# Sign scratch moved to SBUF in bf16, two PSUM buffers for the scaled quarter, and a new column order for the feature loads and the block transpose

A Trainium2 kernel in raw Bass, reviewed for correctness before it was run.

## The reference

~~~python
import numpy as np
import jax
import jax.numpy as jnp
def _softmax(x, axis=-1):
    return jax.nn.softmax(x, axis=axis)
def _gelu(x):
    return jax.nn.gelu(x, approximate=True)
def _silu(x):
    return jax.nn.silu(x)
def _sigmoid(x):
    return jax.nn.sigmoid(x)
def _layernorm(x, axis=-1, eps=1e-05):
    m = jnp.mean(x, axis=axis, keepdims=True)
    v = jnp.var(x, axis=axis, keepdims=True)
    return (x - m) / jnp.sqrt(v + eps)
def _scatter_add(tgt, idx, src, axis=0):
    return tgt.at[idx].add(src)
def _segment_sum(src, seg, n):
    return jax.ops.segment_sum(src, seg, n)
kernel_name = 'mk_adj_resnorm_d1_adj_r2_c579a3'
def setup_inputs(seed: int=0):
    np.random.seed(seed)
    _w = jnp.asarray
    def _rec_inputs():
        import jax
        import jax.numpy as jnp
        _gk = jax.random.key(seed)
        x = -0.0002928 + 1 * jax.random.normal(jax.random.fold_in(_gk, 1), (4096, 256), jnp.float32)
        _a = jax.random.bernoulli(jax.random.fold_in(_gk, 2), 0.00195312, (4096, 4096))
        _a = jnp.logical_or(_a, jnp.swapaxes(_a, -1, -2))
        _a = jnp.logical_or(_a, jnp.eye(4096, dtype=bool))
        _af = _a.astype(jnp.float32)
        _af = _af * jax.random.uniform(jax.random.fold_in(_gk, 3), (4096, 4096), jnp.float32, 0.05, 5.41998)
        adj = _af
        return (x, adj)
    x, adj = _rec_inputs()
    def _L0_gnn_setup():
        import jax, jax.numpy as jnp
        import numpy as np
        N = 4096
        D = 256
        EPS = 1e-12
        key = jax.random.key(seed)
        k1, k2 = jax.random.split(key)
        cur = jax.random.normal(k1, (N, D), dtype=jnp.float32)
        incidence_m = jax.random.normal(k2, (N, N), dtype=jnp.float32)
        return {'cur': cur, 'incidence_m': incidence_m}
    _L0_gnn_all = _L0_gnn_setup()
    _L0_gnn_in = {k: v for k, v in _L0_gnn_all.items() if k in ()}
    del _L0_gnn_all
    return {'x': x, 'adj': adj}
def reference(x, adj):
    import jax
    import jax.numpy as jnp
    def _L0_gnn_ref(cur, incidence_m):
        import jax, jax.numpy as jnp
        import numpy as np
        N = 4096
        D = 256
        EPS = 1e-12
        mask = incidence_m > 0
        head = jax.lax.stop_gradient(mask.astype(incidence_m.dtype))
        head = head / jnp.maximum(jnp.sqrt(jnp.sum(head * head, axis=-1, keepdims=True)), EPS)
        inc = incidence_m + head
        edge_fea = inc @ cur
        edge_degree = jnp.sum(inc, axis=-1, keepdims=True)
        return edge_fea / edge_degree
    x = _layernorm(x + _L0_gnn_ref(x, adj), axis=-1)
    return x
_drawn_inputs = setup_inputs
def setup_inputs(seed=0):
    import zlib
    import numpy as np
    out = dict(_drawn_inputs(seed))
    spreads = {}
    factors = {}
    for name, (base, spread) in spreads.items():
        noise = np.random.default_rng([zlib.crc32(name.encode()), seed]).standard_normal(out[name].shape)
        drawn = base * np.exp(spread * noise) if base else spread * noise
        out[name] = jnp.asarray(drawn.astype(out[name].dtype))
    for name, factor in factors.items():
        out[name] = (out[name] * factor).astype(out[name].dtype)
    return out
~~~

## The kernel before

This version failed with a data race:

~~~text
PsumBankConflict: PSUM bank conflict (core 0): Activation WRITE(scaled0) and the earlier DVE READ(scaled0) both use PSUM bank 2, partitions 0-31, and nothing orders them: the earlier instruction is DVE instruction #3 and engine Activation is only synchronized with DVE instructions through #2. Two engines may not access one 2048-byte PSUM bank within the same 32-partition quadrant at the same time, reads included and whether or not their bytes overlap (here partitions 0-127 on DVE and 0-127 on Activation): the bank is one single-ported RAM per partition and the hardware does not arbitrate. On trn2 the NEFF runs to completion and NRT reports TRAINIUM_NC_ERROR_TYPE_PSUM_COLLISION (NRT_EXEC_COMPLETED_WITH_ERR, code 1004), a colliding read can return corrupted data and a colliding Activation or DVE write is mostly dropped; measured for every pairing of a PE write, an Activation read or write and a DVE read or write in one block, clean across quadrants and across banks. Order the two with a semaphore wait, or put them on different banks. (neuron-cc's scheduler fences such pairs, in a pass concourse does not run; Tile serializes the accesses to each PSUM bank.)
[cut]
~~~

~~~python
import concourse.bass as bass
from concourse import mybir
from contextlib import ExitStack
def gnn_resnorm_kernel(nc: bass.Bass, x: bass.AP, adj: bass.AP, out: bass.AP):
    fp32 = mybir.dt.float32
    fp32r = mybir.dt.float32r
    bf16 = mybir.dt.bfloat16
    ALU = mybir.AluOpType
    ACT = mybir.ActivationFunctionType
    P = 128
    N, D = x.shape
    TILES = N // P
    SQ = 32
    G = P // SQ
    COLS = N // G
    B = COLS // SQ
    NATIVE = 6
    SPLIT = B - NATIVE
    EPS = 1e-5
    SIGN_SCALE = 2.0 ** 60
    SIGN_BIAS = -2.0 ** -90
    FOUR_DMAS = 16 * G
    PORT_ORDER = [0, 2, 1, 3]
    adj_v = adj.rearrange("(t q r) (g c) -> t g r q c", q=G, r=SQ, g=G)
    x_v = x.rearrange("(g b j) d -> g j b d", g=G, j=SQ)
    x_rows = x.rearrange("(t p) d -> t p d", p=P)
    out_rows = out.rearrange("(t p) d -> t p d", p=P)
    ctx = ExitStack()
    with ctx:
        def sb(name, shape, dt):
            return ctx.enter_context(nc.sbuf_tensor(name, shape, dt))
        def pb(name, shape, dt):
            return ctx.enter_context(nc.psum_tensor(name, shape, dt))
        def sem(name):
            return ctx.enter_context(nc.semaphore(name))
        raw = sb("raw", [P, 2, G, COLS], fp32)
        inc = sb("inc", [P, G, COLS], fp32)
        incT = sb("incT", [P, 2, B, G, SQ], fp32)
        x_split = sb("x_split", [P, SPLIT, 2, D], fp32r)
        x_native = sb("x_native", [P, NATIVE, D], fp32)
        inc_split0 = sb("inc_split0", [P, 2, SPLIT, G, SQ], fp32r)
        with nc.sbuf_tensor("x_stage", [P, SPLIT, D], fp32) as x_stage:
            pass
        inc_split1 = sb("inc_split1", [P, 2, SPLIT, G, SQ], fp32r)
        inc_split = [inc_split0, inc_split1]
        rows = sb("rows", [P, 7, D], fp32)
        xres = rows[:, 0:2, :]
        y_main = rows[:, 2, :]
        y = rows[:, 3:5, :]
        result = rows[:, 5:7, :]
        sign_out = pb("sign_out", [P, COLS], fp32)
        part_sums = sb("part_sums", [P, 2, 2, G], fp32)
        count = sb("count", [P, 2, G], fp32)
        norm = sb("norm", [P, 2, G], fp32)
        half = sb("half", [P, G], fp32)
        minus_half = sb("minus_half", [P, 1], fp32)
        sign_bias = sb("sign_bias", [P, 1], fp32)
        table_load = sb("table_load", [P, 1], fp32)
        quad_sum = sb("quad_sum", [P, P], fp32)
        own_quarter = sb("own_quarter", [P, G], fp32)
        deg_pick = sb("deg_pick", [P, G], fp32)
        deg = sb("deg", [P, 1], fp32)
        rdeg = sb("rdeg", [P, 1], fp32)
        stats = sb("stats", [P, 6], fp32)
        stats_seen = sb("stats_seen", [P, 1], fp32)
        mean_var = sb("mean_var", [P, 2, 2], fp32)
        var_eps = sb("var_eps", [P, 2], fp32)
        rstd = sb("rstd", [P, 2], fp32)
        scaled = [pb(f"scaled{i}", [P, COLS], fp32) for i in range(1)]*2
        edge = [pb(f"edge{i}", [P, 512], fp32) for i in range(2)]
        sums = [pb(f"sums{i}", [P, 512], fp32) for i in range(2)]
        first_sums = [sums[0], sums[1], edge[0], edge[1]]
        raw_in = [[sem(f"raw_in{s}{k}") for k in range(G)] for s in range(2)]
        x_in = [sem(f"x_in{i}") for i in range(4)]
        x_native_in = sem("x_native_in")
        x_hi_by_act = sem("x_hi_by_act")
        x_lo_by_pool = sem("x_lo_by_pool")
        x_lo_by_dve = sem("x_lo_by_dve")
        xres_in = [sem(f"xres_in{s}") for s in range(2)]
        consts_ready = sem("consts_ready")
        const_step = sem("const_step")
        signs_ready = sem("signs_ready")
        first_summed = sem("first_summed")
        first_count = sem("first_count")
        first_norm = sem("first_norm")
        summed = sem("summed")
        count_ready = sem("count_ready")
        norm_ready = sem("norm_ready")
        scaled_ready = sem("scaled_ready")
        inc_ready = sem("inc_ready")
        incT_ready = sem("incT_ready")
        hi_by_act = sem("hi_by_act")
        hi_by_pool = sem("hi_by_pool")
        lo_by_pool = sem("lo_by_pool")
        native_done = sem("native_done")
        edge_ready = sem("edge_ready")
        dve_step = sem("dve_step")
        y_ready = sem("y_ready")
        var_ready = sem("var_ready")
        rstd_ready = sem("rstd_ready")
        result_ready = sem("result_ready")
        stored = [sem(f"stored{s}") for s in range(2)]
        block = ctx.enter_context(nc.Block())
        PAIRS = TILES // 2
        FIRST_SPLIT = 2
        X_AT = [0, 7, 14, 20, SPLIT]
        X_LO_POOL = [0, 1]
        X_LO_DVE = [2, 3]
        ACT_HI = [0, 3]
        POOL_HI = [1, 2]
        def x_part(c, h):
            return x_split[:, X_AT[c]:X_AT[c + 1], h, :]
        def x_staged(c):
            return x_stage[:, X_AT[c]:X_AT[c + 1], :]
        def hi_of(s, q):
            return inc_split[s][:, 0, :, q, :]
        def lo_of(s, q):
            return inc_split[s][:, 1, :, q, :]
        def steps_to(t):
            return 5 * t - FIRST_SPLIT if t >= FIRST_SPLIT else 4 * t
        def load_piece(eng, t, s, k, g):
            eng.dma_start(raw[SQ * g:SQ * (g + 1), s, k, :], adj_v[t, g, :, k, :]).then_inc(raw_in[s][k], 16)
        @block.sync
        def _(sp):
            def load_quarter(t, s, k, reuse):
                if reuse:
                    sp.wait_ge(inc_ready, G * t - 2 * G + k + 1)
                for g in PORT_ORDER:
                    load_piece(sp, t, s, k, g)
            def load_residual(t, s, reuse):
                if reuse:
                    sp.wait_ge(y_ready, t - 1)
                sp.dma_start(xres[:, s, :], x_rows[t]).then_inc(xres_in[s], 16)
            def store(t, s):
                sp.wait_ge(result_ready, t + 1)
                sp.dma_start(out_rows[t], result[:, s, :]).then_inc(stored[s], 16)
            for k in range(G):
                for g in (0, 1):
                    load_piece(sp, 0, 0, k, g)
            for g in PORT_ORDER:
                sp.dma_start(x_native[SQ * g:SQ * (g + 1), :, :], x_v[g, :, SPLIT:B, :]).then_inc(x_native_in, 16)
            for k in range(G):
                load_quarter(1, 1, k, False)
            for c in range(4):
                for g in PORT_ORDER:
                    sp.dma_start(x_stage[SQ * g:SQ * (g + 1), X_AT[c]:X_AT[c + 1], :],
                                 x_v[g, :, X_AT[c]:X_AT[c + 1], :]).then_inc(x_in[c], 16)
            for s in range(2):
                load_residual(s, s, False)
            for s in range(2):
                for k in range(G):
                    load_quarter(2 + s, s, k, True)
            with sp.Fori(2, PAIRS) as u:
                for s in range(2):
                    t = 2 * u + s
                    for k in range(G):
                        load_quarter(t, s, k, True)
                    store(t - 4, s)
                    load_residual(t - 2, s, True)
            for s in range(2):
                store(TILES - 4 + s, s)
                load_residual(TILES - 2 + s, s, True)
            for s in range(2):
                store(TILES - 2 + s, s)
            for s in range(2):
                sp.wait_ge(stored[s], 16 * PAIRS)
        @block.scalar
        def _(act):
            def sign_quarter(t, s, u, q, first=False, reuse=True):
                act.wait_ge(raw_in[s][q], (u + 1) * FOUR_DMAS)
                if not first:
                    act.wait_ge(signs_ready, G * t + q)
                if q == 0 and reuse:
                    act.wait_ge(summed, t - 2)
                nc.scalar.activation(sign_out[:, :], raw[:, s, q, :], ACT.Sign, scale=SIGN_SCALE,
                                     bias=sign_bias[:, 0:1], accum_out=part_sums[:, s, 1, q:q + 1]).then_inc(signs_ready, 1)
            def scale_quarter(t, s, q, first=False):
                if first:
                    act.wait_ge(first_norm, q + 1)
                elif q == 0:
                    act.wait_ge(norm_ready, t)
                if not first or q >= 2:
                    act.wait_ge(inc_ready, G * t + q - 1)
                nc.scalar.mul(scaled[q % 2][:, :], raw[:, s, q, :], norm[:, s, q:q + 1]).then_inc(scaled_ready, 1)
            def round_quarter(t, s, q, reuse=True, staged=False):
                if reuse:
                    act.wait_ge(edge_ready, t - 1)
                if staged:
                    act.wait_ge(x_lo_by_pool, len(X_LO_POOL))
                    act.wait_ge(x_lo_by_dve, len(X_LO_DVE))
                act.wait_ge(incT_ready, G * t + q + 1)
                nc.scalar.copy(hi_of(s, q), incT[:, s, 0:SPLIT, q, :]).then_inc(hi_by_act, 1)
            def split_x_hi(c):
                act.wait_ge(x_in[c], FOUR_DMAS)
                nc.scalar.copy(x_part(c, 0), x_staged(c)).then_inc(x_hi_by_act, 1)
            def tile(t, s, u, signs1=True, signs2=True, reuse=True, staged=False):
                scale_quarter(t, s, 2)
                if signs1:
                    sign_quarter(t + 1, 1 - s, u + s, 2)
                    sign_quarter(t + 1, 1 - s, u + s, 3)
                round_quarter(t, s, 0, reuse, staged)
                scale_quarter(t, s, 3)
                if signs2:
                    sign_quarter(t + 2, s, u + 1, 0)
                if signs1:
                    scale_quarter(t + 1, 1 - s, 0)
                if signs2:
                    sign_quarter(t + 2, s, u + 1, 1)
                if signs1:
                    scale_quarter(t + 1, 1 - s, 1)
                round_quarter(t, s, 3, reuse, staged)
            for k in range(G):
                for g in (2, 3):
                    load_piece(act, 0, 0, k, g)
            act.wait_ge(consts_ready, 1)
            nc.scalar.activation(table_load[:, :], sign_bias[:, :], ACT.Sign)
            sign_quarter(0, 0, 0, 0, first=True, reuse=False)
            sign_quarter(0, 0, 0, 1, reuse=False)
            scale_quarter(0, 0, 0, first=True)
            sign_quarter(0, 0, 0, 2, reuse=False)
            scale_quarter(0, 0, 1, first=True)
            sign_quarter(0, 0, 0, 3, reuse=False)
            scale_quarter(0, 0, 2, first=True)
            scale_quarter(0, 0, 3, first=True)
            for q in range(G):
                sign_quarter(1, 1, 0, q, reuse=False)
            for q in range(G):
                scale_quarter(1, 1, q)
            for c in range(4):
                split_x_hi(c)
            for q in range(G):
                sign_quarter(2, 0, 1, q, reuse=False)
            scale_quarter(2, 0, 0)
            scale_quarter(2, 0, 1)
            sign_quarter(3, 1, 1, 0)
            sign_quarter(3, 1, 1, 1)
            tile(2, 0, 1, reuse=False)
            tile(3, 1, 1, staged=True)
            with act.Fori(2, PAIRS - 1) as u:
                tile(2 * u, 0, u)
                tile(2 * u + 1, 1, u)
            tile(TILES - 2, 0, PAIRS - 1, signs2=False)
            tile(TILES - 1, 1, PAIRS - 1, signs1=False, signs2=False)
        @block.gpsimd
        def _(pool):
            nc.gpsimd.memset(quad_sum[:, :], 0.0).then_inc(const_step, 1)
            nc.gpsimd.memset(half[:, :], 0.5)
            nc.gpsimd.memset(minus_half[:, :], -0.5)
            nc.gpsimd.memset(sign_bias[:, :], SIGN_BIAS)
            nc.gpsimd.memset(own_quarter[:, :], 0.0).then_inc(const_step, 1)
            pool.wait_ge(const_step, 2)
            for g in range(G):
                v = quad_sum[:, :].rearrange("p (g j) -> p g j", g=G)
                nc.gpsimd.affine_select(out=v, in_=v, compare_op=ALU.not_equal, fill=0.5, base=-SQ * g,
                                        pattern=[[0, G], [-1, SQ]], channel_multiplier=1).then_inc(const_step, 1)
                pool.wait_ge(const_step, 3 + g)
            for g in range(G):
                last = nc.gpsimd.memset(own_quarter[SQ * g:SQ * (g + 1), g:g + 1], 2.0)
            last.then_inc(consts_ready, 1)
            def norm_of(t, s):
                pool.wait_ge(count_ready, t)
                nc.gpsimd.tensor_tensor(norm[:, s, :], count[:, s, :], half[:, :], ALU.pow).then_inc(norm_ready, 1)
            def rstd_of(t, s):
                pool.wait_ge(var_ready, t + 1)
                nc.gpsimd.tensor_tensor(rstd[:, s:s + 1], var_eps[:, s:s + 1], minus_half[:, :],
                                        ALU.pow).then_inc(rstd_ready, 1)
            def low_quarter(t, s, q, reuse=False, behind=None):
                if reuse:
                    pool.wait_ge(edge_ready, t - 1)
                if behind is not None:
                    pool.wait_ge(incT_ready, G * t + behind + 1)
                t_split = t - FIRST_SPLIT
                if q in ACT_HI:
                    pool.wait_ge(hi_by_act, len(ACT_HI) * t_split + ACT_HI.index(q) + 1)
                else:
                    pool.wait_ge(hi_by_pool, len(POOL_HI) * t_split + POOL_HI.index(q) + 1)
                nc.gpsimd.tensor_tensor(lo_of(s, q), incT[:, s, 0:SPLIT, q, :], hi_of(s, q).bitcast(fp32),
                                        ALU.subtract).then_inc(lo_by_pool, 1)
            def round_quarter(t, s, q):
                nc.gpsimd.tensor_scalar(hi_of(s, q), incT[:, s, 0:SPLIT, q, :], 1.0, 1.0,
                                        ALU.mult, ALU.mult).then_inc(hi_by_pool, 1)
            def split_x_lo(c):
                pool.wait_ge(x_hi_by_act, c + 1)
                nc.gpsimd.tensor_tensor(x_part(c, 1), x_staged(c), x_part(c, 0).bitcast(fp32),
                                        ALU.subtract).then_inc(x_lo_by_pool, 1)
            def tile(t, s, reuse=True, staged=False, more=True):
                if more:
                    norm_of(t + 1, 1 - s)
                if staged:
                    pool.wait_ge(x_hi_by_act, len(X_AT) - 1)
                    pool.wait_ge(x_lo_by_dve, len(X_LO_DVE))
                low_quarter(t, s, 0, reuse, behind=1)
                round_quarter(t, s, 1)
                rstd_of(t - 2, s)
                low_quarter(t, s, 1, behind=2)
                round_quarter(t, s, 2)
                low_quarter(t, s, 2)
                low_quarter(t, s, 3)
            for q in range(G):
                pool.wait_ge(first_count, q + 1)
                nc.gpsimd.tensor_tensor(norm[:, 0, q:q + 1], count[:, 0, q:q + 1], half[:, 0:1],
                                        ALU.pow).then_inc(first_norm, 1)
            norm_of(1, 1)
            for c in X_LO_POOL:
                split_x_lo(c)
            norm_of(2, 0)
            tile(2, 0, reuse=False)
            tile(3, 1, staged=True)
            with pool.Fori(2, PAIRS - 1) as u:
                tile(2 * u, 0)
                tile(2 * u + 1, 1)
            tile(TILES - 2, 0)
            tile(TILES - 1, 1, more=False)
            for s in range(2):
                rstd_of(TILES - 2 + s, s)
        @block.vector
        def _(dve):
            def split_x_lo(c):
                dve.wait_ge(x_hi_by_act, c + 1)
                nc.vector.tensor_tensor(x_part(c, 1), x_staged(c), x_part(c, 0).bitcast(fp32),
                                        ALU.subtract).then_inc(x_lo_by_dve, 1)
            def first_count_of(q):
                dve.wait_ge(first_summed, q + 1)
                nc.vector.tensor_scalar(count[:, 0, q:q + 1], first_sums[q][:, 0:1], float(N // 2), 1.0,
                                        ALU.add, ALU.max).then_inc(first_count, 1)
            def count_of(t, s):
                dve.wait_ge(summed, t)
                nc.vector.tensor_scalar(count[:, s, :], sums[s][:, G:2 * G], float(N // 2), 1.0,
                                        ALU.add, ALU.max).then_inc(count_ready, 1)
            def inc_quarter(t, s, q, reuse=True, reuse_deg=True):
                if reuse:
                    dve.wait_ge(incT_ready, G * t - G + q + 1)
                if reuse_deg and q == 0:
                    dve.wait_ge(summed, t)
                dve.wait_ge(scaled_ready, G * t + q + 1)
                nc.vector.scalar_tensor_tensor(inc[:, q, :], raw[:, s, q, :], 0.0, scaled[q % 2][:, :],
                                               ALU.is_gt, ALU.add,
                                               accum_out=part_sums[:, s, 0, q:q + 1]).then_inc(inc_ready, 1)
            def transpose_quarter(t, s, q, slot_split=True, reuse_slot=True):
                if q == 0:
                    if slot_split:
                        dve.wait_ge(lo_by_pool, G * (t - FIRST_SPLIT) - G)
                    elif reuse_slot:
                        dve.wait_ge(edge_ready, t - 1)
                    if slot_split:
                        dve.wait_ge(native_done, t - 1 - FIRST_SPLIT)
                dve.wait_ge(inc_ready, G * t + q + 1)
                nc.vector.transpose(incT[:, s, :, q, :],
                                    inc[:, q, :].rearrange("p (b j) -> p b j", j=SQ)).then_inc(incT_ready, 1)
            def residual(t, s, u, native=False):
                def step(ins):
                    ins.then_inc(dve_step, 1)
                def after(k):
                    dve.wait_ge(dve_step, steps_to(t) + k - (1 if native and k > 2 else 0))
                dve.wait_ge(summed, t + 2)
                step(nc.vector.scalar_tensor_tensor(deg_pick[:, :], sums[s][:, 0:G], 1.0, own_quarter[:, :],
                                                    ALU.mult, ALU.mult, accum_out=deg[:, :]))
                yield
                after(1)
                step(nc.vector.reciprocal(rdeg[:, :], deg[:, :]))
                yield
                dve.wait_ge(edge_ready, t + 1)
                dve.wait_ge(xres_in[s], 16 * (u + 1))
                after(2)
                if native:
                    nc.vector.scalar_tensor_tensor(y[:, s, :], edge[s][:, 0:D], rdeg[:, :], xres[:, s, :],
                                                   ALU.mult, ALU.add).then_inc(y_ready, 1)
                else:
                    step(nc.vector.scalar_tensor_tensor(y_main[:, :], edge[s][:, D:2 * D], rdeg[:, :], xres[:, s, :],
                                                        ALU.mult, ALU.add))
                    yield
                    after(3)
                    nc.vector.scalar_tensor_tensor(y[:, s, :], edge[s][:, 0:D], rdeg[:, :], y_main[:, :],
                                                   ALU.mult, ALU.add).then_inc(y_ready, 1)
                yield
                dve.wait_ge(y_ready, t + 1)
                step(nc.vector.bn_stats(stats[:, :], y[:, s, :]))
                yield
                after(4)
                nc.vector.tensor_copy(stats_seen[:, :], stats[:, 0:1])
                step(nc.vector.bn_aggr(mean_var[:, s, :], stats[:, :]))
                yield
                after(5)
                nc.vector.tensor_scalar(var_eps[:, s:s + 1], mean_var[:, s, 1:2], EPS, None,
                                        ALU.add).then_inc(var_ready, 1)
                yield
            def normalise(t, s, u, reuse):
                dve.wait_ge(rstd_ready, t + 1)
                if reuse:
                    dve.wait_ge(stored[s], 16 * u)
                nc.vector.tensor_scalar(result[:, s, :], y[:, s, :], mean_var[:, s, 0:1], rstd[:, s:s + 1],
                                        ALU.subtract, ALU.mult).then_inc(result_ready, 1)
            def tile(t, s, u, native=False, slot_split=True, norm_before=True, reuse_result=True, more=True):
                steps = residual(t - 2, s, u - 1, native)
                inc_quarter(t, s, 0)
                next(steps, None)
                if norm_before:
                    normalise(t - 3, 1 - s, u - 2 + s, reuse_result)
                inc_quarter(t, s, 1)
                next(steps, None)
                transpose_quarter(t, s, 0, slot_split)
                next(steps, None)
                inc_quarter(t, s, 2)
                next(steps, None)
                if more:
                    count_of(t + 1, 1 - s)
                transpose_quarter(t, s, 1, slot_split)
                next(steps, None)
                inc_quarter(t, s, 3)
                next(steps, None)
                transpose_quarter(t, s, 2, slot_split)
                next(steps, None)
                transpose_quarter(t, s, 3, slot_split)
            first_count_of(0)
            first_count_of(1)
            inc_quarter(0, 0, 0, False, False)
            first_count_of(2)
            transpose_quarter(0, 0, 0, False, False)
            inc_quarter(0, 0, 1, False, False)
            first_count_of(3)
            transpose_quarter(0, 0, 1, False, False)
            inc_quarter(0, 0, 2, False, False)
            transpose_quarter(0, 0, 2, False, False)
            inc_quarter(0, 0, 3, False, False)
            transpose_quarter(0, 0, 3, False, False)
            count_of(1, 1)
            for q in range(G):
                inc_quarter(1, 1, q, True, False)
                transpose_quarter(1, 1, q, False, False)
            for c in X_LO_DVE:
                split_x_lo(c)
            count_of(2, 0)
            tile(2, 0, 1, native=True, slot_split=False, norm_before=False)
            tile(3, 1, 1, native=True, slot_split=False, reuse_result=False)
            tile(4, 0, 2, reuse_result=False)
            tile(5, 1, 2)
            with dve.Fori(3, PAIRS - 1) as u:
                tile(2 * u, 0, u)
                tile(2 * u + 1, 1, u)
            tile(TILES - 2, 0, PAIRS - 1)
            tile(TILES - 1, 1, PAIRS - 1, more=False)
            normalise(TILES - 3, 1, PAIRS - 2, True)
            for s in range(2):
                for _ in residual(TILES - 2 + s, s, PAIRS - 1):
                    pass
                normalise(TILES - 2 + s, s, PAIRS - 1, True)
        @block.tensor
        def _(pe):
            def sum_first(q):
                pe.wait_ge(signs_ready, q + 1)
                nc.tensor.matmul(first_sums[q][:, 0:1], quad_sum[:, :], part_sums[:, 0, 1, q:q + 1],
                                 start=True, stop=True).then_inc(first_summed, 1)
            def sum_signs(t, s):
                pe.wait_ge(signs_ready, G * t + G)
                nc.tensor.matmul(sums[s][:, G:2 * G], quad_sum[:, :], part_sums[:, s, 1, :],
                                 start=True, stop=True).then_inc(summed, 1)
            def sum_quadrants(t, s, reuse=True, signs=True, first=False):
                pe.wait_ge(incT_ready, G * t + G)
                if signs:
                    pe.wait_ge(signs_ready, G * t + 3 * G)
                if first:
                    pe.wait_ge(first_count, G)
                else:
                    pe.wait_ge(count_ready, t)
                if reuse:
                    pe.wait_ge(dve_step, steps_to(t - 2) + 1)
                nc.tensor.matmul(sums[s][:, 0:2 * G], quad_sum[:, :],
                                 part_sums[:, s, :, :].rearrange("p k q -> p (k q)"),
                                 start=True, stop=True).then_inc(summed, 1)
            def native_matmul(s, b, x_of_b, start, stop):
                return nc.tensor.matmul(edge[s][:, 0:D], incT[:, s, b, :, :].rearrange("p q j -> p (q j)"), x_of_b,
                                        start=start, stop=stop)
            def native_tile(t, s, middle):
                pe.wait_ge(incT_ready, G * t + G)
                if t == 0:
                    pe.wait_ge(x_native_in, FOUR_DMAS)
                for n in range(NATIVE):
                    if n in middle:
                        middle[n]()
                    native_matmul(s, SPLIT + n, x_native[:, n, :], n == 0, False)
                for b in range(SPLIT):
                    if t == 0 and b in X_AT:
                        pe.wait_ge(x_in[X_AT.index(b)], FOUR_DMAS)
                    if NATIVE + b in middle:
                        middle[NATIVE + b]()
                    last = native_matmul(s, b, x_stage[:, b, :], False, b == SPLIT - 1)
                return last
            def native_products(t, s, signs):
                pe.wait_ge(incT_ready, G * t + G)
                pe.wait_ge(y_ready, t - 1)
                for n in range(NATIVE):
                    last = native_matmul(s, SPLIT + n, x_native[:, n, :], n == 0, False)
                    if n == SUMS_AT:
                        sum_quadrants(t, s, signs=signs)
                last.then_inc(native_done, 1)
            def split_products(t, s, first):
                pe.wait_ge(lo_by_pool, G * (t - FIRST_SPLIT) + G)
                if first:
                    pe.wait_ge(x_lo_by_pool, len(X_LO_POOL))
                    pe.wait_ge(x_lo_by_dve, len(X_LO_DVE))
                for b in range(SPLIT):
                    for c0, c1 in ((0, D), (D, 2 * D)) if b == 0 else ((0, 2 * D),):
                        nc.tensor.matmul(edge[s][:, c0:c1], inc_split[s][:, 0, b, :, :].rearrange("p q j -> p (q j)"),
                                         x_split[:, b, :, :].rearrange("p h d -> p (h d)")[:, c0:c1],
                                         start=False, stop=False)
                    last = nc.tensor.matmul(edge[s][:, D:2 * D], inc_split[s][:, 1, b, :, :].rearrange("p q j -> p (q j)"),
                                            x_split[:, b, 0, :], start=False, stop=(b == SPLIT - 1))
                last.then_inc(edge_ready, 1)
            SUMS_AT = 3
            def tile(t, s, signs=True, first=False):
                native_products(t, s, signs)
                split_products(t, s, first)
            pe.wait_ge(consts_ready, 1)
            for q in range(G):
                sum_first(q)
            native_tile(0, 0, {3: lambda: sum_signs(1, 1)}).then_inc(edge_ready, 1)
            native_tile(1, 1, {12: lambda: sum_quadrants(0, 0, reuse=False, first=True),
                               26: lambda: sum_quadrants(1, 1, reuse=False)}).then_inc(edge_ready, 1)
            tile(2, 0, first=True)
            tile(3, 1)
            with pe.Fori(2, PAIRS - 1) as u:
                for s in range(2):
                    tile(2 * u + s, s)
            tile(TILES - 2, 0, signs=False)
            tile(TILES - 1, 1, signs=False)
_INS = ["x", "adj"]
def kernel(**inputs):
    import numpy as _np
    import concourse.bacc as _bacc
    from concourse import mybir as _mybir
    from concourse.bass_utils import run_bass_kernel_spmd as _run
    nc = _bacc.Bacc("TRN2", target_bir_lowering=False, num_devices=1)
    arrays, args = {}, []
    for name in _INS:
        a = _np.ascontiguousarray(inputs[name])
        arrays[f"in_{name}_dram"] = a
        args.append(nc.dram_tensor(f"in_{name}_dram", a.shape, _mybir.dt.from_np(a.dtype), kind="ExternalInput").ap())
    shape = inputs["x"].shape
    args.append(nc.dram_tensor("out_0_dram", shape, _mybir.dt.float32, kind="ExternalOutput").ap())
    gnn_resnorm_kernel(nc, *args)
    r = _run(nc, [arrays], core_ids=[0])
    return r.results[0]["out_0_dram"]
~~~

## The change

The sign pass needs only its accumulated sum, so its elementwise output moves to a bf16 SBUF scratch. The PSUM space this frees gives the scaled quarter two buffers, so the Scalar engine can fill one while the Vector engine reads the other. The feature rows are also regrouped so that each partition holds 32 consecutive rows of `x`, which makes the loads long contiguous runs. The transpose of the incidence quarter reads its columns in the matching order, so the contraction is unchanged.

~~~diff
--- before.py
+++ after.py
@@ -21,9 +21,9 @@
     SIGN_BIAS = -2.0 ** -90
     FOUR_DMAS = 16 * G
     PORT_ORDER = [0, 2, 1, 3]
     adj_v = adj.rearrange("(t q r) (g c) -> t g r q c", q=G, r=SQ, g=G)
-    x_v = x.rearrange("(g b j) d -> g j b d", g=G, j=SQ)
+    x_v = x.rearrange("(g j b) d -> g j b d", g=G, j=SQ)
     x_rows = x.rearrange("(t p) d -> t p d", p=P)
     out_rows = out.rearrange("(t p) d -> t p d", p=P)
     ctx = ExitStack()
     with ctx:
@@ -47,9 +47,9 @@
         xres = rows[:, 0:2, :]
         y_main = rows[:, 2, :]
         y = rows[:, 3:5, :]
         result = rows[:, 5:7, :]
-        sign_out = pb("sign_out", [P, COLS], fp32)
+        sign_out = sb("sign_out", [P, COLS], bf16)
         part_sums = sb("part_sums", [P, 2, 2, G], fp32)
         count = sb("count", [P, 2, G], fp32)
         norm = sb("norm", [P, 2, G], fp32)
         half = sb("half", [P, G], fp32)
@@ -65,9 +65,9 @@
         stats_seen = sb("stats_seen", [P, 1], fp32)
         mean_var = sb("mean_var", [P, 2, 2], fp32)
         var_eps = sb("var_eps", [P, 2], fp32)
         rstd = sb("rstd", [P, 2], fp32)
-        scaled = [pb(f"scaled{i}", [P, COLS], fp32) for i in range(1)]*2
+        scaled = [pb(f"scaled{i}", [P, COLS], fp32) for i in range(2)]
         edge = [pb(f"edge{i}", [P, 512], fp32) for i in range(2)]
         sums = [pb(f"sums{i}", [P, 512], fp32) for i in range(2)]
         first_sums = [sums[0], sums[1], edge[0], edge[1]]
         raw_in = [[sem(f"raw_in{s}{k}") for k in range(G)] for s in range(2)]
@@ -345,9 +345,9 @@
                     if slot_split:
                         dve.wait_ge(native_done, t - 1 - FIRST_SPLIT)
                 dve.wait_ge(inc_ready, G * t + q + 1)
                 nc.vector.transpose(incT[:, s, :, q, :],
-                                    inc[:, q, :].rearrange("p (b j) -> p b j", j=SQ)).then_inc(incT_ready, 1)
+                                    inc[:, q, :].rearrange("p (j b) -> p b j", j=SQ)).then_inc(incT_ready, 1)
             def residual(t, s, u, native=False):
                 def step(ins):
                     ins.then_inc(dve_step, 1)
                 def after(k):
~~~

## The check

The check is the build for the chip, then a run in the instruction-level simulator with its race detector on. The run must end, and the outputs must be finite and agree with the reference within bounds. The ways it can end:

A. it passes
B. a data race: two accesses to the same memory (SBUF, PSUM or DRAM) that nothing orders, a PSUM bank conflict among them
C. a semaphore race: a wait that different increments can meet, or an increment or clear that is not ordered with a wait and can change what the wait sees
D. deadlock or hang: instructions wait on each other for ever, whether the build finds the cycle, the simulator stops, or the run times out
E. NaN or inf turns up in an output or on the way
F. wrong values: finite, but they differ from the reference by more than the check allows
G. a read of memory that was never written or still holds another tile's data, or an access out of bounds
H. the build refuses the kernel: no space, an operand or instruction that the hardware rules do not allow, or a check of the builder such as low-precision accumulation
I. the chip stops the program with an error

## The review, before the run

**PSUM `scaled`, the earlier fault.**
- Activation writes `scaled[q % 2]` and DVE reads it in `inc_quarter`. There are now two distinct tensors of 4 KiB, two banks each.
- `scale_quarter` waits `inc_ready >= G * t + q - 1`. That means the quarter with running number 4t+q-2 has been consumed, which is the previous user of the same buffer.
- For tile 0, q=0 and q=1 need no wait, and q=2 and q=3 wait for 1 and 2. The old conflict at q=1 is gone because q=1 uses the other banks.
- Bank budget: `scaled` 4, `edge` 2, `sums` 2, which is exactly 8.

**`sign_out` in SBUF.**
- Only Activation writes it, and nobody reads it. Write after write is covered by `act.wait_ge(signs_ready, G * t + q)`; the order of signs across `tile` calls is strictly sequential, two quarters per half tile.
- The count comes from `accum_out`, which stays fp32. The values are ±1, so bf16 loses nothing.
- SBUF per partition is about 197 KiB for the large tensors, 2 KiB for `sign_out` and under 1 KiB of small ones. That is about 200 KiB against the roughly 208 KiB usable that the Trainium skill's SBUF page gives.

**Layout.**
- With B=32, `x_v` puts row g·1024 + j·32 + b at partition 32g+j, block b.
- The transpose input `"p (j b) -> p b j"` gives block b the columns j·32+b, so `incT[32g+j, s, b, q, r]` is column g·1024 + j·32 + b of row (q, r). Both sides of the contraction name the same node.
- `x_native` uses b = `SPLIT`+n and `x_stage` uses b from 0; both match `native_matmul` and `split_products`.
- The degree and count sums do not depend on column order. `x_rows` and `out_rows` are separate views.
- The strided read has inner step 32. The shape is unchanged, and the output was already strided.

**Other PSUM banks.**
- `edge[s]`: `native_products` waits `y_ready >= t-1`, so y(t-2) has been written and `edge[s]` of tile t-2 has been read. `first_sums` on the edge banks is read before `incT_ready` reaches 4.
- `sums[s]`: `sum_quadrants` waits `count_ready >= t` and `steps_to(t-2)+1`.
- The step counts are right: 4 per native residual and 5 later, so `steps_to(2)` is 8.
- The first native matmul has `start=True`, which clears the bank's `has_written` bits, not its data. The two halves for b=0 are split so that the upper half overwrites and the lower accumulates.

**Reuse in flight.**
- `raw`: SP waits for the `inc_ready` of tile t-2, quarter k, which follows both Activation reads.
- `incT`: the transpose waits `lo_by_pool` at 4(t-3) and `native_done` at t-3, exactly tile t-2.
- `x_stage` shares bytes with `inc_split1`. Tile 3 waits `edge_ready >= 2`, both `x_lo` semaphores and, on Pool, `x_hi_by_act`.
- `part_sums`: signs wait `summed >= t-2`, and inc sums wait `summed >= t`. `sum_quadrants(t)` brings `summed` to t+2.
- `result` and `xres`: the `stored` and `y_ready` counts match through the tail. `stored` ends at 256 per slot.

**Deadlock.**
- `sum_quadrants(1,1)` needs 16 signs. The last two follow `scale_quarter(2,0,2)`, which needs `inc_ready` 9, hence `summed` 2 from the earlier middle hook. No cycle.
- At the end, `sum_quadrants(29)` needs 128 signs, exactly 4·32. `residual(30)` needs the reload behind `store(28)`, which needs `normalise(28)` in tile 31.

**Numerics.** Scaling each row by sqrt(count) cancels in edge/degree. The degree is positive because every kept weight is at least 0.05 and the diagonal is set. The hi/lo split keeps three of the four products, and the dropped lo·lo is negligible.

**Least trusted place:** the strided `nc.vector.transpose` together with `x_v`, since a mismatch there gives finite wrong values. The index algebra closes. The remaining doubt is that the earlier run stopped before most of the schedule was exercised.

Chances: A 87%, B 4%, C 1%, D 2%, E 1%, F 3%, G 1%, H 1%, I 0%.

Forecast: A

## The result

The version passed the check. It also gave the right result on a Trainium2 chip.

## Why

**The two `scaled` buffers.** Before the change, `scaled = [pb(f"scaled{i}", [P, COLS], fp32) for i in range(1)]*2` put the same tensor in the list twice. The index `scaled[q % 2]` therefore never changed memory.

The waits were written for two buffers. `act.wait_ge(inc_ready, G * t + q - 1)` numbers the quarters n = 4t+q and waits for n-1 reads, so quarter n-2 has been read but quarter n-1 may still be in progress. At tile 0, q=1 there is no `inc_ready` wait at all, only `act.wait_ge(first_norm, q + 1)`.

The failed run shows this. DVE's first three compute instructions are `first_count_of(0)`, `first_count_of(1)` and `inc_quarter(0, 0, 0, False, False)`. The second `first_norm` rests on the second count, which fits "only synchronized with DVE instructions through #2" while the read was #3.

With `range(2)` the buffer of quarter n was last read by quarter n-2, and the old waits are exactly enough. The storage under `scaled` changed for this; no semaphore line did.

**The room for the second buffer.** `COLS` is 1024, so one fp32 `[P, COLS]` tensor takes 4 KiB, or two banks. The banks are now 4 for `scaled`, 2 for `edge` and 2 for `sums`, which is all eight. Keeping `sign_out` in PSUM as well would need ten; this was not run.

In SBUF, `sign_out` costs 2 KiB on top of about 197 KiB of large tensors, and the build accepted the total. The bf16 type belongs with the move: the Trainium skill's PSUM page asks for 4-byte dtypes from ScalarE writes to PSUM. A bf16 `sign_out` left in PSUM would break that rule (not run).

Nothing reads `sign_out`. The count comes from `accum_out=part_sums[:, s, 1, q:q + 1]`, which stays fp32. Successive writes of the scratch are ordered by `act.wait_ge(signs_ready, G * t + q)`.

**The new column order.** `x_v` with `"(g j b) d -> g j b d"` puts row g·1024 + j·32 + b at partition 32g+j, block b. The transpose input `"p (j b) -> p b j"` sends the same column to the same partition and block of `incT`. Each matmul contracts over partitions for one block, so both operands name the same node.

The sums over columns do not depend on order, and `x_rows` and `out_rows` are separate views. The small slip is to change only one of the two patterns. Both the old and the new patterns fix `j` at `SQ`, so every shape would still fit and the result would be finite and wrong; this was not run.

**The rest of the schedule.** It was not edited, but the failed run did not clear it, since the reported conflict came at tile 0. Its counts close:
- `sum_quadrants(t)` brings `summed` to t+2, which the sign and increment waits assume.
- `steps_to(2)` is 8, four steps for each of the two native residuals.
- `lo_by_pool` at 4(t-3) and `native_done` at t-3 mean that the reads of tile t-2's `incT` slot are finished before it is overwritten.
- The column sums in the `edge` banks are read before `first_count`, which leads through `first_norm`, `scaled_ready` and `inc_ready` to the `incT_ready` that the first native tile waits for.

**What is not settled.** Three edits were made together. No run shows the buffer change without the layout change, or a 4-byte `sign_out` in SBUF. The size of the numerical error is not shown, and neither is any gain in speed.

## On a chip

A simulator pass leaves open whether ScalarE's table-based results match on silicon; the Trainium skill's ScalarE page says that functions are evaluated from tables with a per-function error budget. Here the chip result was also right, but how many executions were made and how long they took is not shown.

## The review in hindsight

The forecast was right. The step that decided it was the arithmetic on `inc_ready >= G * t + q - 1`: it gave quarter 4t+q-2 as the last one consumed and checked that this is the previous user of the same buffer. The review also placed the old conflict at q=1 of tile 0, which agrees with the instruction numbers in the tool message.

The second deciding step was to derive the node index on both sides of the contraction, since equal shapes could not have shown a mismatch.

One link was weaker. "The shape is unchanged, and the output was already strided" takes a strided transpose input to be legal without support from a rule; the build and both runs closed that point. The claim that `first_sums` on the edge banks is read before `incT_ready` reaches 4 is correct, but the chain of semaphores behind it was not written out.

## What to carry to other kernels

When a list of buffers is indexed by parity, check that its entries are distinct tensors, then work out which earlier use each wait covers. A wait that is right for two buffers is one use short for one. Recount the PSUM banks when a buffer is added, and check the dtype rule when a scratch moves between PSUM and SBUF. When a layout is permuted, derive the index on both sides of the contraction, because a one-sided change of order can leave every shape as it was and pass every shape check.
